# A change to a kernel

A Trainium2 kernel in raw Bass. Each change is traced through the code before it is run; then its result is given, and at the end why.

## The inputs

From the reference program:

~~~python
kernel_name = 'mk_gnn_resnorm_d4_gnn_r64_4f5d85'
~~~

The reference program's inputs, by name, type and shape:

~~~text
x: float32 [100000, 32]
src: int32 [50000]
dst: int32 [50000]
edge_attr_2: float32 [50000, 2]
edge_attr_32: float32 [50000, 32]
node_vec1: float32 [100000, 1]
node_vec1_n2: float32 [100000, 1]
L0_gnn_weight: float32 [25, 32, 32]
L0_gnn_root_weight: float32 [32, 32]
L0_gnn_att_weight: float32 [64]
L0_gnn_bias: float32 [32]
L1_gnn_eps: float32 [5]
L1_gnn_W1: float32 [5, 32, 32]
L1_gnn_b1: float32 [5, 32]
L1_gnn_W2: float32 [5, 32, 32]
L1_gnn_b2: float32 [5, 32]
~~~

## The kernel

This version passes the check below. Parts that the changes do not touch are left out, as marked.

~~~python
from contextlib import ExitStack
# ... lines 2 to 7 stand in the diff
AX_X = mybir.AxisListType.X
P = 128
G = 4
ROW = G * P
NEG_BIG = -2.0 ** 126
# ... lines 13 to 18 stand in the diff
    if not (isinstance(value, int) and value <= 0):
        eng.wait_ge(sem, value)
class Chain:
    def __init__(self, eng, sem, per, first=0):
        self.eng, self.sem, self.per, self.first = eng, sem, per, first
        self.base, self.n = first, 0
    def body(self, number):
        self.base, self.n = self.first + number * self.per, 0
    def step(self, ins):
        ins.then_inc(self.sem, 1)
        self.n += 1
    def wait(self, n=None):
        self.eng.wait_ge(self.sem, self.base + (self.n if n is None else n))
def gnn_program(nc, x, src, dst, edge_attr_2, edge_attr_32, node_vec1, node_vec1_n2,
                spline_w, root_w, att_w, bias, gine_eps, gine_w1, gine_b1, gine_w2, gine_b2, out):
    N, D = x.shape
# ... lines 35 to 38 left out
    B = P // D
    COLS = -(-N // P)
    NT = COLS * P
    LASTP = N - (P - 1) * COLS
# ... lines 43 to 54 left out
    TILES = -(-(MAIN + 1) // (2 * G)) * 2 * G
    NG = TILES // G
# ... lines 57 to 59 left out
    SW = D + 3
    AW = D + 1
# ... lines 62 to 66 left out
    with ExitStack() as ctx:
        def sb(name, shape, dt=F32):
            return ctx.enter_context(nc.sbuf_tensor(name, shape, dt))
        def sem(name):
            return ctx.enter_context(nc.semaphore(name))
        def pair(name):
            return [sem(name + "_0"), sem(name + "_1")]
# ... lines 74 to 78 left out
        src_rel = sb("src_rel", [P, TILES])
        dst_rel = sb("dst_rel", [P, TILES])
        dst_first = sb("dst_first", [P, TILES], I32)
        attr2 = sb("attr2", [P, TILES, 2])
# ... lines 83 to 88 stand in the diff
        att1 = sb("att1", [P, D])
        att2 = sb("att2", [P, D])
        bias_b = sb("bias_b", [P, D])
# ... lines 92 to 103 left out
        xg = [sb(f"xg{k}", [P, G, D]) for k in range(2)]
        src_at = [sb(f"src_at{k}", [P, G], I32) for k in range(2)]
        dst_at = [sb(f"dst_at{k}", [P, G], I32) for k in range(2)]
        first_at = [sb(f"first_at{k}", [P, G], I32) for k in range(2)]
        key_at = [sb(f"key_at{k}", [P, G]) for k in range(2)]
        st = [sb(f"st{k}", [P, G, SW]) for k in range(2)]
        st_new = [sb(f"st_new{k}", [P, G, SW]) for k in range(2)]
        msg = [sb(f"msg{k}", [P, G, D]) for k in range(2)]
        val = [sb(f"val{k}", [P, G, AW]) for k in range(2)]
        tmax = [sb(f"tmax{k}", [P, 2, G]) for k in range(2)]
        expo = [sb(f"expo{k}", [P, 2, G]) for k in range(2)]
        count = [sb(f"count{k}", [P, G]) for k in range(2)]
# ... lines 116 to 121 stand in the diff
            if start is not None:
                at[0] = start
            n = 1
            for s in shape:
                n *= s
            v = arena[:, at[0]:at[0] + n]
            at[0] += n
            assert at[0] <= ARENA
            if len(shape) == 2:
                v = v.rearrange("p (a b) -> p a b", a=shape[0])
            if len(shape) == 3:
# ... lines 133 to 146 stand in the diff
        sq = [cut([CH, D]), cut([CH, D])]
        xT, hT, oT = ([cut([STEP * D]) for _ in range(2)] for _ in range(3))
        scratch = sb("scratch", [P, B, D])
        small = sb("small", [P, 2, 8, CH])
        psum = ctx.enter_context(nc.psum_tensor("psum", [P, 8, 512], F32))
        pool_consts = sem("pool_consts")
        cleared = sem("cleared")
        factors_cleared = sem("factors_cleared")
        pool_turns, sp_turns = sem("pool_turns"), sem("sp_turns")
        edges_in, consts_in, nodes_in, last_stored = sem("edges_in"), sem("consts_in"), sem("nodes_in"), sem("last_stored")
        setup, setup_steps = sem("setup"), sem("setup_steps")
        zeroed = sem("zeroed")
        x_in = pair("x_in")
        turned, turned_sb, mixed, unmixed = sem("turned"), sem("turned_sb"), sem("mixed"), sem("unmixed")
        rooted = sem("rooted")
        init_stored = pair("init_stored")
        e0 = sem("e0_steps")
        rows_at, keys_at, dst_rows_at = sem("rows_at"), sem("keys_at"), sem("dst_rows_at")
        x_got, st_got = pair("x_got"), pair("st_got")
        z_ready, z_turned, z_turned_sb, y_ready = sem("z_ready"), sem("z_turned"), sem("z_turned_sb"), sem("y_ready")
        y_used, t_ready, t_row, max_ready = sem("y_used"), sem("t_ready"), sem("t_row"), sem("max_ready")
# ... lines 168 to 173 stand in the diff
        g_rows_at, g_keys_at, g_firsts_at = sem("g_rows_at"), sem("g_keys_at"), sem("g_firsts_at")
        g_got, attr_in = pair("g_got"), pair("attr_in")
        g_key_row, g_same, g_sent_in, g_relu, g_sum, g_sum_sb = (sem("g_key_row"), sem("g_same"), sem("g_sent_in"),
                                                                 sem("g_relu"), sem("g_sum"), sem("g_sum_sb"))
        agg_sent = pair("agg_sent")
        n_steps = [sem(f"n{l}_steps") for l in range(4)]
        n_in = pair("n_in")
        n_expo_in, n_expo_out, n_share, n_scaled = sem("n_expo_in"), sem("n_expo_out"), sem("n_share"), sem("n_scaled")
        n_y, n_centred, n_squared, n_rstd, n_done = (sem("n_y"), sem("n_centred"), sem("n_squared"), sem("n_rstd"),
                                                     sem("n_done"))
        n_shared = sem("n_shared")
        n_var, n_std = sem("n_var"), sem("n_std")
        n_weighted = sem("n_weighted")
        m_h, m_turned, m_turned_sb, m_hid, m_hid_sb, m_out, m_out_sb, m_back, m_back_used = (
            sem("m_h"), sem("m_turned"), sem("m_turned_sb"), sem("m_hid"), sem("m_hid_sb"), sem("m_out"),
            sem("m_out_sb"), sem("m_back"), sem("m_back_used"))
# ... lines 190 to 199 left out
        def bank(b, width=512):
            return psum[:, b, 0:width]
# ... lines 202 to 237 left out
            for m in range(len(STEPS[1]) - lag, len(STEPS[1])):
                number = CHUNKS * len(STEPS[0]) + m
                yield (number, m % 2, STEPS[1][m], TAIL) if m >= 0 else (number, m % 2, STEPS[0][m], CH)
# ... lines 241 to 251 stand in the diff
            eng.wait_ge(zeroed, 16 * 3)
        def after_initial(eng):
            for s in range(2):
                eng.wait_ge(init_stored[s], 32 * SLOT_USES[s] + 32 * (1 - s))
        def after_states(eng):
            for k in range(2):
                eng.wait_ge(st_sent[k], 16 * G * (NG // 2))
        def after_nodes(eng, l):
            for s in range(2):
                eng.wait_ge(x_stored[s], 16 * SLOT_USES[s] * (l + 1))
        def after_edges(eng, l):
            for k in range(2):
                eng.wait_ge(agg_sent[k], 16 * G * (NG // 2) * l)
# ... lines 265 to 268 left out
        def last_cols(i, s):
            return max(0, min(CH, LASTP - (2 * i + s) * CH)) if isinstance(i, int) else CH
        assert (2 * HALF - 2) * CH <= LASTP < CHUNKS * CH
        def x_loaded(i, s):
            if not isinstance(i, int):
                return 48 * (i + 1)
            return sum(48 if last_cols(m, s) else 32 for m in range(i + 1))
        def in_layer(l, i, s):
# ... lines 277 to 283 stand in the diff
        def _(sp):
            sp.wait_ge(cleared, 1)
            for row, to in ((src, src_row), (dst, dst_row)):
                sp.dma_start(to[:, 0:MAIN], row[0:MAIN * P].rearrange("(p t) -> p t", p=P)).then_inc(edges_in, 16)
                sp.dma_start(to[0:REST, MAIN:MAIN + 1],
# ... lines 289 to 292 left out
            def const(to, of):
                sp.dma_start(to, of).then_inc(consts_in, 16)
# ... lines 295 to 301 left out
            for i in range(K):
                to = w_a[i * D:(i + 1) * D, :, :] if i < B else w_b[:, :, :]
# ... lines 304 to 308 left out
            def load_x(i, s, n):
# ... lines 310 to 313 left out
                to = y[s].rearrange("p c w -> p (c w)")
                sp.dma_start(to[0:HEAD, 0:n * D], x_head[:, ds(c, n * D)]).then_inc(x_in[s], 16)
                sp.dma_start(to[HEAD:P - 1, 0:n * D], x_mid[:, ds(c, n * D)]).then_inc(x_in[s], 16)
                have = last_cols(i, s)
                if have:
                    sp.dma_start(to[P - 1:P, 0:have * D], x_last[:, ds(c, have * D)]).then_inc(x_in[s], 16)
# ... lines 320 to 352 left out
            def load_nodes(l):
                def body(i, s, n):
                    if l == 1:
                        wait(sp, m_h, 2 * i + s - 1)
                    else:
                        wait(sp, n_centred, in_layer(l, i, s) - 1)
                    if l == 0:
                        c = cols(i, s) * SW
                        for t in range(2):
                            sp.dma_start(node_in[s][t][:, 0:n, :].rearrange("p c w -> p (c w)"),
                                         table(state[t], SW)[:, ds(c, n * SW)]).then_inc(n_in[s], 16)
                    else:
                        w = AW if l == 1 else D
                        sp.dma_start(node_in[s][0].rearrange("p c w -> p (c w)")[:, 0:n * w],
                                     table(agg[l], w)[:, ds(cols(i, s) * w, n * w)]).then_inc(n_in[s], 16)
                return body
            def store_nodes(l, i, s, n):
# ... lines 370 to 378 left out
                else:
                    sp.dma_start(out_head[:, ds(c, n * D)], xs_flat[0:HEAD, ds(c, n * D)]).then_inc(out_stored[s], 16)
                    sp.dma_start(out_mid[:, ds(c, n * D)], xs_flat[HEAD:P - 1, ds(c, n * D)]).then_inc(out_stored[s], 16)
# ... lines 382 to 404 left out
            for v, to in ((node_vec1, cj), (node_vec1_n2, ci)):
                for a, b in ((0, HEAD), (HEAD, P - 1)):
                    sp.dma_start(to[a:b, :], v[a * COLS:b * COLS, :].rearrange("(p c) a -> p (c a)", p=b - a)).then_inc(nodes_in, 16)
                sp.dma_start(to[P - 1:P, 0:LASTP], v[(P - 1) * COLS:N, :].rearrange("(p c) a -> p (c a)", p=1)).then_inc(nodes_in, 16)
# ... lines 409 to 417 left out
        def _(pool):
            nc.gpsimd.memset(ident[:, :], 0.0)
            nc.gpsimd.memset(earlier[:, :], 1.0).then_inc(pool_consts, 1)
            nc.gpsimd.iota(spare_i[:, :], [[P, G]], base=TRASH, channel_multiplier=1)
            pool.wait_ge(pool_consts, 1)
# ... lines 423 to 429 stand in the diff
                    nc.gpsimd.indirect_dma_start(to[:, t, :], None, of, bass.IndirectOffsetOnAxis(rows[:, t:t + 1], 0),
                                                 bounds_check=of.shape[0] - 1, oob_is_err=True).then_inc(done, 16)
            def scatter(to, rows, of, done, **add):
                pool.sem_inc(pool_turns, 1)
                for t in range(G):
                    nc.gpsimd.indirect_dma_start(to, bass.IndirectOffsetOnAxis(rows[:, t:t + 1], 0), of[:, t, :], None,
                                                 bounds_check=RT - 1, oob_is_err=True, **add).then_inc(done, 16)
            def gather_x(k):
                gather(xg[k], xt[0], dst_at[k], x_got[k])
            def send_states(i, k):
                pool.wait_ge(st_ready, 2 * i + k + 1)
                pool.wait_ge(first_ready, 2 * i + k + 1)
                scatter(state[k], first_at[k], st_new[k], st_sent[k])
            def body0(i, k):
                pool.wait_ge(rows_at, 2 * i + k + 1)
                wait(pool, st_sent[k], 16 * G * i)
# ... lines 446 to 455 stand in the diff
            after_initial(pool)
            groups(pool, body0)
            send_states(NG // 2 - 1, 1)
            def nodes(l):
# ... lines 460 to 463 left out
                def scale(i, s, n):
# ... lines 465 to 477 left out
                def finish(i, s, n):
                    x_now = xs[:, ds(cols(i, s), n), :]
                    if l != 2:
                        pool.wait_ge(n_rstd, in_layer(l, i, s) + 1)
                        pool.sem_inc(pool_turns, 1)
                        nc.gpsimd.tensor_tensor(x_now, y[s][:, 0:n, :], factor(small[:, s, 7, 0:n], n),
                                                ALU.mult).then_inc(n_done, 1)
                    else:
                        pool.wait_ge(n_done, in_layer(l, i, s) + 1)
                        wait(pool, x_stored[s], 16 * (2 * SLOT_USES[s] + i))
                        nc.gpsimd.tensor_tensor(flat(node_in[s][1], n), x_now, factor(cj[:, ds(cols(i, s), n)], n),
                                                ALU.mult).then_inc(n_weighted, 1)
                def body(i, s, n):
                    if l == 0:
                        scale(i, s, n)
                    if l >= 2 and behind(i, s):
                        scale(*behind(i, s))
                    if before(i, s):
                        finish(*before(i, s))
# ... lines 497 to 503 left out
            def edges(l):
                def get(i, k):
                    pool.wait_ge(g_rows_at, (l - 1) * NG + 2 * i + k + 1)
                    gather(xg[k], xt[l], src_at[k], g_got[k])
                def body(i, k):
                    g = (l - 1) * NG + 2 * i + k
                    pool.wait_ge(g_sum_sb, g + 1)
                    pool.wait_ge(g_firsts_at, g + 1)
                    wait(pool, agg_sent[1 - k], 16 * G * ((l - 1) * (NG // 2) + i + k))
                    scatter(agg[l], first_at[k], sums[k][:, :, 0:AW if l == 1 else D], agg_sent[k], compute_op=ALU.add)
                    if not is_last(i, k, 2):
                        get(i + 1, k)
# ... lines 516 to 528 left out
        def _(act):
            copy = nc.scalar.copy
            def turned_x(i, s, n):
                for step, k, c, n in steps_at(i, s, n, 0):
# ... lines 533 to 535 left out
                    copy(xT[k][0:rows, 0:wide], psum[0:rows, k, 0:wide]).then_inc(turned_sb, 1)
            act.wait_ge(setup, 1)
            def stage_dst(i, k):
                copy(dst_at[k][:, :], dst_row[:, ds((2 * i + k) * G, G)]).then_inc(dst_rows_at, 1)
            def stage_keys(i, k, key, done):
                copy(key_at[k][:, :], key[:, ds((2 * i + k) * G, G)]).then_inc(done, 1)
            def stage_src(i, k, done):
                copy(src_at[k][:, :], src_row[:, ds((2 * i + k) * G, G)]).then_inc(done, 1)
            for k in range(2):
                stage_dst(0, k)
# ... lines 546 to 584 stand in the diff
                    q = in_layer(l, i, s)
                    act.wait_ge(n_centred, q + 1)
                    wait(act, n_var, q - 1)
                    nc.scalar.activation(sq[s][:, 0:n, :], y[s][:, 0:n, :], ACT.Square, scale=D ** -0.5).then_inc(n_squared, 1)
# ... lines 589 to 592 left out
                def turn(step, k, c, n):
# ... lines 594 to 596 left out
                    copy(xT[k][0:rows, 0:wide], psum[0:rows, k, 0:wide]).then_inc(m_turned_sb, 1)
# ... lines 598 to 609 left out
                def body(i, s, n):
                    if before(i, s):
                        deviation(*before(i, s))
                    if l == 0:
                        act.wait_ge(n_expo_in, 2 * i + s + 1)
                        v = small[:, s, 0:2, 0:n]
                        nc.scalar.activation(v, v, ACT.Exp).then_inc(n_expo_out, 1)
                    square(i, s, n)
# ... lines 618 to 643 left out
            def edges(l):
# ... lines 645 to 647 left out
                def body(i, k):
                    g = (l - 1) * NG + 2 * i + k
                    act.wait_ge(g_got[k], 16 * G * ((l - 1) * (NG // 2) + i + 1))
                    if not is_last(i, k, 2):
                        act.wait_ge(g_key_row, g + 1)
                        act.wait_ge(g_same, g + 1)
                        prepare(i + 1, k)
                    if l == 1:
                        act.wait_ge(g_sent_in, g + 1)
                        wait(act, g_sum, g - 1)
                        nc.scalar.activation(val[k][:, :, 0:D], xg[k][:, :, :], ACT.Relu).then_inc(g_relu, 1)
                    wait(act, agg_sent[k], 16 * G * ((l - 1) * (NG // 2) + i))
                    if l > 1:
                        copy(first_at[k][:, :], dst_first[:, ds((2 * i + k) * G, G)]).then_inc(g_firsts_at, 1)
                    act.wait_ge(g_sum, g + 1)
                    w = AW if l == 1 else D
                    copy(sums[k][:, :, 0:w], bank(6 + k, G * w).rearrange("p (t w) -> p t w", w=w)).then_inc(g_sum_sb, 1)
# ... lines 665 to 673 left out
        def _(pe):
            pe.wait_ge(pool_consts, 2)
            pe.wait_ge(setup, 2)
            def turn_x(step, k, c, n, s):
                rows, wide = sizes(n, c)
                wait(pe, turned_sb, step - 1)
                for b in range(0, wide, P):
                    last = nc.tensor.transpose(psum[0:rows, k, b:b + P],
                                               y[s].rearrange("p c w -> p (c w)")[:, c * D + b:c * D + b + rows],
                                               ident[:, :])
                last.then_inc(turned, 1)
            def mix_x(step, k, c, n):
# ... lines 686 to 688 left out
                for b in range(0, wide, P):
                    o = psum[:, 2 + k, b // P * (P + B):(b // P + 1) * (P + B)]
                    last = nc.tensor.matmul(o, xT[k][0:rows, b:b + P], root[0:rows, :], start=True, stop=True)
                last.then_inc(mixed, 1)
# ... lines 693 to 700 left out
                mix_x(*st_)
            def rows_of(to, column):
                for t in range(G):
# ... lines 704 to 714 stand in the diff
                    nc.tensor.transpose(psum[:, 2, t * P:(t + 1) * P],
                                        z[:, t, 0:B, :].rearrange("p k d -> p (k d)"), ident[:, :])
                    last = nc.tensor.transpose(psum[0:D, 3, t * P:(t + 1) * P], z[:, t, B, :], ident[:, :])
                last.then_inc(z_turned, 1)
            def spline0(i, k):
                g = 2 * i + k
                pe.wait_ge(z_turned_sb, g + 1)
                wait(pe, y_used, g)
                for t in range(G):
                    o = psum[:, 4 + t // 2, t % 2 * K * D:(t % 2 + 1) * K * D]
                    nc.tensor.matmul(o, zt_a[:, t * P:(t + 1) * P], w_a[:, :, :].rearrange("p j o -> p (j o)"),
                                     start=True, stop=False)
                    last = nc.tensor.matmul(o, zt_b[0:D, t * P:(t + 1) * P],
                                            w_b[:, :, :].rearrange("p j o -> p (j o)"), start=False, stop=True)
                last.then_inc(y_ready, 1)
            def logits0(i, k):
                g = 2 * i + k
# ... lines 732 to 759 stand in the diff
                    g = (l - 1) * NG + 2 * i + k
                    pe.wait_ge(g_keys_at, g + 1)
                    wait(pe, g_same, g - 1)
                    rows_of(bank(k), key_at[k]).then_inc(g_key_row, 1)
                def body(i, k):
                    g = (l - 1) * NG + 2 * i + k
                    if not is_last(i, k, 1):
                        prepare(i + k, 1 - k)
                    pe.wait_ge(g_same, g + 1)
                    if l == 1:
                        pe.wait_ge(g_relu, g + 1)
# ... lines 771 to 777 stand in the diff
            def turn(step, k, c, n, s):
                rows, wide = sizes(n, c)
                wait(pe, m_turned_sb, step - 1)
                for b in range(0, wide, P):
                    last = nc.tensor.transpose(
                        psum[0:rows, k, b:b + P],
                        node_in[s][1].rearrange("p c w -> p (c w)")[:, c * D + b:c * D + b + rows], ident[:, :])
                last.then_inc(m_turned, 1)
# ... lines 786 to 797 left out
            def turn_back(step, k, c, n):
# ... lines 799 to 801 left out
                for b in range(0, wide, P):
                    last = nc.tensor.transpose(psum[:, 6 + k, b:b + rows], oT[k][0:rows, b:b + P],
                                               ident[0:rows, 0:rows])
                last.then_inc(m_back, 1)
# ... lines 806 to 823 left out
        def _(dve):
# ... lines 825 to 835 left out
            dve.wait_ge(pool_consts, 2)
            for row, key in ((src_row, src_key), (dst_row, dst_key)):
                v.tensor_copy(key[:, :], row[:, :])
            link(v.tensor_copy(spare[:, :], spare_i[:, :]))
            for row, key in ((src_row, src_key), (dst_row, dst_key)):
# ... lines 841 to 846 stand in the diff
                                     key[:, :].rearrange("p (n t) -> p n t", t=G),
                                     spare[:, :].unsqueeze(1).to_broadcast([P, NG, G]), ALU.subtract))
                link(v.scalar_tensor_tensor(out=rel[:, :], in0=key[:, :], scalar=0.0, in1=rel[:, :],
                                            op0=ALU.is_ge, op1=ALU.mult))
# ... lines 851 to 878 left out
            link(v.tensor_scalar(p4, p4, float(K - 1), 0.0, ALU.mult, ALU.max))
            link(v.tensor_scalar(p4, p4, float(K - 1), None, ALU.min))
            up = zt_a[:, 0:TILES]
            for d in range(2):
                for n in range(K):
                    link(v.tensor_scalar(up, attr2[:, :, d], -1.0, float(n + 1), ALU.mult, ALU.add))
                    link(v.tensor_scalar(hat[d][:, :, n], attr2[:, :, d], float(1 - n), None, ALU.add))
# ... lines 886 to 893 stand in the diff
                    v.tensor_tensor(t, count[k][:, :], spare[:, :], ALU.add)
                v.tensor_tensor(to[0], count[k][:, :], spare[:, :], ALU.add).then_inc(done, 1)
            def count_earlier(k):
# ... lines 897 to 903 stand in the diff
            def knots0(i, k):
                g = 2 * i + k
                dve.wait_ge(x_got[k], 16 * G * (i + 1))
                wait(dve, z_turned, g)
                h = hat[0][:, ds(g * G, G), :]
                v.tensor_tensor(z, xg[k][:, :, :].unsqueeze(2).to_broadcast([P, G, K, D]),
# ... lines 910 to 924 stand in the diff
                h = hat[1][:, ds(g * G, G), :]
                for b in range(2):
                    last = v.tensor_tensor(
                        ty[:, 2 * b:2 * b + 2, :, :],
                        psum[:, 4 + b, 0:2 * K * D].rearrange("p (t j o) -> p t j o", t=2, j=K),
                        h[:, 2 * b:2 * b + 2, :].unsqueeze(3).to_broadcast([P, 2, K, D]), ALU.mult)
                last.then_inc(y_used, 1)
                dve.wait_ge(y_used, g + 1)
                c.step(v.tensor_reduce(msg[k][:, :, :], ty.rearrange("p t j o -> p t o j"), AX_X, ALU.add))
                c.wait()
                c.step(v.tensor_tensor(lw, msg[k][:, :, :], att2[:, :].unsqueeze(1).to_broadcast([P, G, D]), ALU.mult))
# ... lines 936 to 947 stand in the diff
            def body0(i, k):
                g = 2 * i + k
                ahead = not is_last(i, k, 1)
# ... lines 951 to 957 stand in the diff
                old_max, new_max = st[k][:, :, 1], st_new[k][:, :, 1]
                c.step(v.tensor_tensor(u, u, st[k][:, :, 0].unsqueeze(1).to_broadcast([P, 2, G]), ALU.add))
                c.wait()
                c.step(v.scalar_tensor_tensor(out=u, in0=u, scalar=SLOPE, in1=u, op0=ALU.mult, op1=ALU.max))
                c.wait()
                c.step(v.tensor_tensor(new_max, u[:, 1, :], old_max, ALU.max))
                v.tensor_copy(st_new[k][:, :, 0], st[k][:, :, 0])
# ... lines 965 to 997 stand in the diff
            groups(dve, body0)
            def nodes(l):
                c = Chain(dve, n_steps[l], N_STEPS[l])
                def front(i, s, n, halfway):
# ... lines 1002 to 1006 left out
                    if l == 0:
# ... lines 1008 to 1012 left out
                        v.tensor_tensor(sm(1), b[:, :, 1], sm(2), ALU.subtract).then_inc(n_expo_in, 1)
# ... lines 1014 to 1023 left out
                        v.tensor_tensor(sm(3), sm(1), sm(2), ALU.mult).then_inc(n_share, 1)
# ... lines 1025 to 1076 left out
                def body(i, s, n):
                    c.body(2 * i + s)
                    if l == 1 and not (isinstance(i, int) and 2 * i + s + 2 > CHUNKS):
                        mlp_input(i + 1, s, TAIL if isinstance(i, int) and i == HALF - 1 else CH)
                    last = before(i, s)
                    if last:
                        variance(*last)
                    front(i, s, n, lambda: last and back(*last))
                    assert c.n == N_STEPS[l]
# ... lines 1086 to 1093 left out
            for f in (cj, ci):
                last = v.memset(f[P - 32:P, LASTP:COLS], 0.0)
            last.then_inc(factors_cleared, 1)
            for k in range(2):
                v.memset(val[k][:, :, D], 1.0)
            def edges(l):
                nonlocal c
                c = Chain(dve, ge[l], 2)
                def body(i, k):
                    c.body(2 * i + k)
                    g = (l - 1) * NG + 2 * i + k
                    dve.wait_ge(g_key_row, g + 1)
                    wait(dve, g_sum, g - 1)
                    for a in range(G):
                        w = (a + 1) * P
                        last = v.tensor_scalar(same[k][:, a, 0:w], bank(k)[:, 0:w], key_at[k][:, a:a + 1], None,
                                               ALU.is_equal)
                    last.then_inc(g_same, 1)
                    if l == 1:
                        dve.wait_ge(attr_in[k], attr_loaded(i, k))
                        dve.wait_ge(g_got[k], 16 * G * (i + 1))
                        v.tensor_tensor(xg[k][:, :, :], xg[k][:, :, :], attr[k][:, :, :], ALU.add).then_inc(g_sent_in, 1)
                        dve.wait_ge(g_same, g + 1)
                        count_earlier(k)
# ... lines 1118 to 1124 stand in the diff
                edges(l)
                after_edges(dve, l)
                nodes(l)
# ... lines 1128 to 1146 left out
    for i, (shape, dtype) in enumerate(_OUTS):
# ... lines 1148 to 1153 left out
~~~

## The check

Each version is built for the chip and then run in the instruction-level simulator with its race detector on. The run must end, and the outputs must be finite and agree with the reference within bounds. A version can fail by a data race, a semaphore race, a deadlock, NaN or inf, wrong values, a read of memory that it has not written, or a refusal by the build. The simulator fills memory that was never written with NaN and refuses most reads of bytes that still belong to an earlier tile.

## Change 1, to the kernel above

~~~diff
--- before.py
+++ after.py
@@ -2,6 +2,7 @@
 import concourse.bass as bass
 from concourse import mybir
 F32 = mybir.dt.float32
+BF16 = mybir.dt.bfloat16
 I32 = mybir.dt.int32
 ALU = mybir.AluOpType
 ACT = mybir.ActivationFunctionType
@@ -13,6 +14,7 @@
 SLOPE = 0.2
 LN_EPS = 1e-5
 DEN_EPS = 1e-16
+PARTS = 3
 def ds(start, size):
     return bass.ds(start, size)
 def wait(eng, sem, value):
@@ -83,6 +85,8 @@
         hat = [sb("hat0", [P, TILES, K]), sb("hat1", [P, TILES, K])]
         ident = sb("ident", [P, P])
         earlier = sb("earlier", [P, ROW])
+        earlier_own = sb("earlier_own", [P, P], BF16)
+        one16 = sb("one16", [P, 1], BF16)
         spare_i = sb("spare_i", [P, G], I32)
         spare = sb("spare", [P, G])
         root = sb("root", [P, P + B])
@@ -116,6 +120,7 @@
         attr = [sb(f"attr{k}", [P, G, D]) for k in range(2)]
         sums = [sb(f"sums{k}", [P, G, AW]) for k in range(2)]
         ARENA = 15168
+        ZERO0 = 1048
         arena = sb("arena", [P, ARENA])
         at = [0]
         def cut(shape, start=None):
@@ -133,14 +138,21 @@
                 v = v.rearrange("p (a b c) -> p a b c", a=shape[0], b=shape[1])
             return v
         same = [cut([G, ROW], 0), cut([G, ROW])]
-        apart = cut([G, ROW])
-        junk = cut([sum(range(1, G + 1)) * P])
+        same16 = [cut([G * ROW // 2], k * G * ROW).bitcast(BF16).rearrange("p (a b) -> p a b", a=G) for k in range(2)]
+        apart = cut([G * ROW // 2], 2 * G * ROW).bitcast(BF16).rearrange("p (a b) -> p a b", a=G)
+        key_sb = cut([ROW])
+        own = cut([G * P // 2]).bitcast(BF16).rearrange("p (a b) -> p a b", a=G)
+        rest = cut([G, AW])
+        parts = cut([G * PARTS * AW // 2]).bitcast(BF16).rearrange("p (a c w) -> p a c w", a=G, c=PARTS)
+        products = cut([sum(range(1, G + 1)) * P])
+        logits16 = products[:, 0:G * ROW // 2].bitcast(BF16).rearrange("p (a b) -> p a b", a=G)
         z = cut([G, K, D])
         ty = cut([G, K, D])
         zt_a = cut([ROW])
         zt_b = cut([ROW])
         lw = cut([G, D])
-        ZERO = 1048
+        assert at[0] <= ARENA - ZERO0
+        ZERO = ZERO0
         zeros = cut([ZERO], ARENA - ZERO)
         node_in = [[cut([CH, SW], 0), cut([CH, SW])], [cut([CH, SW]), cut([CH, SW])]]
         y = [cut([CH, D]), cut([CH, D])]
@@ -168,6 +180,7 @@
         key_row, apart_ready, same_ready = sem("key_row"), sem("apart_ready"), sem("same_ready")
         expo_in, expo_out, val_ready, sum_ready, st_ready = (sem("expo_in"), sem("expo_out"), sem("val_ready"),
                                                              sem("sum_ready"), sem("st_ready"))
+        key_copied, own_ready, count_ready = sem("key_copied"), sem("own_ready"), sem("count_ready")
         first_ready = sem("first_ready")
         st_sent = pair("st_sent")
         ge = [None] + [sem(f"e{l}_steps") for l in (1, 2, 3)]
@@ -241,11 +254,12 @@
         def groups(eng, body):
             body(0, 0)
             body(0, 1)
-            with eng.Fori(1, NG // 2 - 1) as i:
+            with eng.Fori(1, NG // 2 - 2) as i:
                 body(i, 0)
                 body(i, 1)
-            body(NG // 2 - 1, 0)
-            body(NG // 2 - 1, 1)
+            for i in (NG // 2 - 2, NG // 2 - 1):
+                body(i, 0)
+                body(i, 1)
         def is_last(i, k, ahead):
             return isinstance(i, int) and 2 * i + k + ahead >= NG
         def after_zeroing(eng):
@@ -277,7 +291,7 @@
             return l * (CHUNKS + 1) + 2 * i + s
         def attr_loaded(i, k):
             return 16 * (i + 1) + 16 * is_last(i, k, 1)
-        E0_STEPS = 8
+        E0_STEPS = 12
         N_STEPS = (10, 2, 3, 3)
         block = ctx.enter_context(nc.Block())
         @block.sync
@@ -423,7 +437,9 @@
             nc.gpsimd.affine_select(out=ident[:, :], in_=ident[:, :], compare_op=ALU.not_equal, fill=1.0,
                                     base=0, pattern=[[-1, P]], channel_multiplier=1)
             nc.gpsimd.affine_select(out=earlier[:, ROW - P:ROW], in_=earlier[:, ROW - P:ROW], compare_op=ALU.is_gt,
-                                    fill=0.0, base=0, pattern=[[-1, P]], channel_multiplier=1).then_inc(pool_consts, 1)
+                                    fill=0.0, base=0, pattern=[[-1, P]], channel_multiplier=1)
+            nc.gpsimd.affine_select(out=key_sb[:, 0:P], in_=earlier[:, 0:P], compare_op=ALU.is_gt,
+                                    fill=0.0, base=0, pattern=[[1, P]], channel_multiplier=-1).then_inc(pool_consts, 1)
             def gather(to, of, rows, done):
                 pool.sem_inc(pool_turns, 1)
                 for t in range(G):
@@ -446,10 +462,11 @@
                 gather(st[k], state[k], src_at[k], st_got[k])
                 if not (isinstance(i, int) and 2 * i + k == 0):
                     send_states(i - 1 + k, 1 - k)
-                if not is_last(i, k, 2):
-                    pool.wait_ge(dst_rows_at, 2 * i + k + 3)
-                    pool.wait_ge(z_ready, 2 * i + k + 1)
-                    gather_x(k)
+                for ahead in (2, 3) if isinstance(i, int) and 2 * i + k == 0 else (3,):
+                    if not is_last(i, k, ahead):
+                        pool.wait_ge(dst_rows_at, 2 * i + k + ahead + 1)
+                        pool.wait_ge(z_ready, 2 * i + k + ahead - 1)
+                        gather_x((k + ahead) % 2)
             for k in range(2):
                 pool.wait_ge(dst_rows_at, k + 1)
                 gather_x(k)
@@ -546,39 +563,51 @@
                 stage_keys(0, k, src_key, keys_at)
                 stage_src(0, k, rows_at)
             chunks(act, turned_x)
-            def ahead0(i, k):
+            def turned0(i, k):
                 g = 2 * i + k
                 act.wait_ge(z_turned, g + 1)
                 wait(act, y_ready, g)
                 copy(zt_a, bank(2))
                 copy(zt_b[0:D, :], psum[0:D, 3, :]).then_inc(z_turned_sb, 1)
+            def key_row0(i, k):
+                g = 2 * i + k
+                act.wait_ge(key_row, g + 1)
+                wait(act, apart_ready, g)
+                copy(key_sb, bank(0)).then_inc(key_copied, 1)
             def same0(i, k):
                 g = 2 * i + k
                 act.wait_ge(apart_ready, g + 1)
                 wait(act, sum_ready, g - 1)
                 for a in range(G):
-                    last = nc.scalar.activation(same[k][:, a, 0:(a + 1) * P], apart[:, a, 0:(a + 1) * P],
+                    last = nc.scalar.activation(same16[k][:, a, :], apart[:, a, :],
                                                 ACT.Identity, bias=one[:, 0:1], scale=-1.0 / NEG_BIG)
                 last.then_inc(same_ready, 1)
             def body0(i, k):
                 g = 2 * i + k
+                if not is_last(i, k, 3):
+                    act.wait_ge(z_ready, g + 2)
+                    stage_dst(i + 1 + k, 1 - k)
                 if not is_last(i, k, 2):
-                    act.wait_ge(z_ready, g + 1)
                     act.wait_ge(apart_ready, g + 1)
                     act.wait_ge(key_row, g + 1)
-                    stage_dst(i + 1, k)
                     stage_keys(i + 1, k, src_key, keys_at)
-                if not is_last(i, k, 1):
-                    ahead0(i + k, 1 - k)
                 act.wait_ge(expo_in, g + 1)
                 nc.scalar.activation(expo[k][:, :, :], expo[k][:, :, :], ACT.Exp).then_inc(expo_out, 1)
                 if not is_last(i, k, 2):
                     stage_src(i + 1, k, rows_at)
+                    turned0(i + 1, k)
                 if not is_last(i, k, 1):
                     same0(i + k, 1 - k)
+                if not is_last(i, k, 2):
+                    key_row0(i + 1, k)
             after_initial(act)
-            ahead0(0, 0)
+            turned0(0, 0)
+            key_row0(0, 0)
+            act.wait_ge(z_ready, 1)
+            stage_dst(1, 0)
+            turned0(0, 1)
             same0(0, 0)
+            key_row0(0, 1)
             groups(act, body0)
             def nodes(l):
                 def square(i, s, n):
@@ -704,11 +733,13 @@
                     last = nc.tensor.transpose(to[:, t * P:(t + 1) * P], column[:, t:t + 1].to_broadcast([P, P]),
                                                ident[:, :])
                 return last
+            def keys0(i, k):
+                g = 2 * i + k
+                pe.wait_ge(keys_at, g + 1)
+                wait(pe, key_copied, g)
+                rows_of(bank(0), key_at[k]).then_inc(key_row, 1)
             def turn0(i, k):
                 g = 2 * i + k
-                pe.wait_ge(keys_at, g + 1)
-                wait(pe, apart_ready, g)
-                rows_of(bank(0), key_at[k]).then_inc(key_row, 1)
                 pe.wait_ge(z_ready, g + 1)
                 wait(pe, z_turned_sb, g)
                 for t in range(G):
@@ -732,28 +763,50 @@
                 pe.wait_ge(t_ready, g + 1)
                 wait(pe, max_ready, g)
                 rows_of(bank(1), tmax[k][:, 0, :]).then_inc(t_row, 1)
-            def sum_shared(k, v, w, done):
+            def count0(i, k):
+                g = 2 * i + k
+                pe.wait_ge(own_ready, g + 1)
+                wait(pe, st_ready, g - 1)
+                for a in range(G):
+                    o = psum[:, 6 + k, 500 + a:501 + a]
+                    for b in range(a):
+                        nc.tensor.matmul(o, same16[k][:, b, a * P:(a + 1) * P], one16[:, :], start=(b == 0), stop=False)
+                    last = nc.tensor.matmul(o, own[:, a, :], one16[:, :], start=(a == 0), stop=True)
+                last.then_inc(count_ready, 1)
+            def sum_shared(k, matrices, v, w, done):
                 for a in range(G):
                     for b in range(a, G):
-                        last = nc.tensor.matmul(psum[:, 6 + k, a * w:(a + 1) * w], same[k][:, b, a * P:(a + 1) * P],
-                                                v[:, b, 0:w], start=(b == a), stop=(b == G - 1))
+                        last = nc.tensor.matmul(psum[:, 6 + k, a * w:(a + 1) * w], matrices[:, b, a * P:(a + 1) * P],
+                                                v(b), start=(b == a), stop=(b == G - 1))
                 last.then_inc(done, 1)
-            def body0(i, k):
-                g = 2 * i + k
-                ahead = not is_last(i, k, 1)
-                if ahead:
-                    turn0(i + k, 1 - k)
-                    spline0(i + k, 1 - k)
+            def sum0(i, k):
+                g = 2 * i + k
                 pe.wait_ge(val_ready, g + 1)
                 pe.wait_ge(same_ready, g + 1)
-                wait(pe, st_ready, g - 1)
-                sum_shared(k, val[k], AW, sum_ready)
-                if ahead:
+                pe.wait_ge(first_ready, g + 1)
+                sum_shared(k, same16[k], lambda b: parts[:, b, :, :].rearrange("p c w -> p (c w)"),
+                           PARTS * AW, sum_ready)
+            def body0(i, k):
+                if not is_last(i, k, 1):
                     logits0(i + k, 1 - k)
+                if not is_last(i, k, 2):
+                    turn0(i + 1, k)
+                sum0(i, k)
+                if not is_last(i, k, 2):
+                    spline0(i + 1, k)
+                if not is_last(i, k, 1):
+                    count0(i + k, 1 - k)
+                if not is_last(i, k, 2):
+                    keys0(i + 1, k)
             after_initial(pe)
+            keys0(0, 0)
             turn0(0, 0)
             spline0(0, 0)
+            turn0(0, 1)
             logits0(0, 0)
+            spline0(0, 1)
+            count0(0, 0)
+            keys0(0, 1)
             groups(pe, body0)
             def edges(l):
                 def prepare(i, k):
@@ -771,7 +824,8 @@
                     else:
                         pe.wait_ge(g_got[k], 16 * G * ((l - 1) * (NG // 2) + i + 1))
                     wait(pe, g_sum_sb, g - 1)
-                    sum_shared(k, val[k] if l == 1 else xg[k], AW if l == 1 else D, g_sum)
+                    of = val[k] if l == 1 else xg[k]
+                    sum_shared(k, same[k], lambda b: of[:, b, :], AW if l == 1 else D, g_sum)
                 after_nodes(pe, l - 1)
                 prepare(0, 0)
                 groups(pe, body)
@@ -841,6 +895,8 @@
                 v.tensor_scalar(row[:, :], key[:, :], 0.0, None, ALU.max)
             v.memset(one[:, :], 1.0)
             v.memset(ln_eps[:, :], LN_EPS)
+            v.memset(one16[:, :], 1.0)
+            v.tensor_copy(earlier_own[:, :], key_sb[:, 0:P])
             link(v.memset(zeros, 0.0))
             for key, rel in ((src_key, src_rel), (dst_key, dst_rel)):
                 link(v.tensor_tensor(rel[:, :].rearrange("p (n t) -> p n t", t=G),
@@ -886,8 +942,8 @@
                     link(v.tensor_tensor(hat[d][:, :, n], hat[d][:, :, n], up, ALU.min))
                 link(v.tensor_scalar(hat[d][:, :, :], hat[d][:, :, :], 0.0, None, ALU.max))
             c = Chain(dve, e0, 0)
-            def first_edges(k, rel, to, done):
-                c.step(v.scalar_tensor_tensor(out=count[k][:, :], in0=count[k][:, :], scalar=0.0, in1=rel,
+            def first_edges(k, counts, rel, to, done):
+                c.step(v.scalar_tensor_tensor(out=count[k][:, :], in0=counts, scalar=0.0, in1=rel,
                                               op0=ALU.is_equal, op1=ALU.mult))
                 c.wait()
                 for t in to[1:]:
@@ -897,7 +953,7 @@
                 for a in range(G):
                     w = (a + 1) * P
                     at = a * (a + 1) // 2 * P
-                    last = v.tensor_tensor_reduce(out=junk[:, at:at + w], in0=same[k][:, a, 0:w],
+                    last = v.tensor_tensor_reduce(out=products[:, at:at + w], in0=same[k][:, a, 0:w],
                                                   in1=earlier[:, ROW - w:ROW], scale=1.0, scalar=0.0,
                                                   op0=ALU.mult, op1=ALU.add, accum_out=count[k][:, a:a + 1])
                 c.step(last)
@@ -910,15 +966,19 @@
                                 h.unsqueeze(3).to_broadcast([P, G, K, D]), ALU.mult).then_inc(z_ready, 1)
             def apart0(i, k):
                 g = 2 * i + k
-                dve.wait_ge(key_row, g + 1)
+                dve.wait_ge(key_copied, g + 1)
                 wait(dve, same_ready, g)
                 for a in range(G):
-                    last = v.tensor_scalar(apart[:, a, :], bank(0), key_at[k][:, a:a + 1], NEG_BIG,
+                    last = v.tensor_scalar(apart[:, a, :], key_sb, key_at[k][:, a:a + 1], NEG_BIG,
                                            ALU.not_equal, ALU.mult)
                 last.then_inc(apart_ready, 1)
-            def earlier0(i, k):
-                dve.wait_ge(same_ready, 2 * i + k + 1)
-                count_earlier(k)
+            def own0(i, k):
+                g = 2 * i + k
+                dve.wait_ge(same_ready, g + 1)
+                wait(dve, count_ready, g)
+                for a in range(G):
+                    last = v.tensor_tensor(own[:, a, :], same16[k][:, a, a * P:(a + 1) * P], earlier_own[:, :], ALU.mult)
+                last.then_inc(own_ready, 1)
             def message0(i, k):
                 g = 2 * i + k
                 dve.wait_ge(y_ready, g + 1)
@@ -936,12 +996,13 @@
                 c.wait()
                 v.tensor_reduce(tmax[k][:, 0, :], lw, AX_X, ALU.add).then_inc(t_ready, 1)
             def first0(i, k):
+                dve.wait_ge(count_ready, 2 * i + k + 1)
                 wait(dve, st_sent[k], 16 * G * i)
-                dve.wait_ge(t_row, 2 * i + k + 1)
-                first_edges(k, src_rel[:, ds((2 * i + k) * G, G)], [first_at[k][:, :]], first_ready)
+                first_edges(k, psum[:, 6 + k, 500:500 + G], src_rel[:, ds((2 * i + k) * G, G)],
+                            [first_at[k][:, :]], first_ready)
             def max0(i, k):
                 for a in range(G):
-                    last = v.tensor_tensor_reduce(out=apart[:, a, :], in0=apart[:, a, :], in1=bank(1), scale=1.0,
+                    last = v.tensor_tensor_reduce(out=logits16[:, a, :], in0=apart[:, a, :], in1=bank(1), scale=1.0,
                                                   scalar=NEG_BIG, op0=ALU.add, op1=ALU.max,
                                                   accum_out=tmax[k][:, 1, a:a + 1])
                 last.then_inc(max_ready, 1)
@@ -951,7 +1012,7 @@
                 j, o = i + k, 1 - k
                 c.body(g)
                 if ahead:
-                    knots0(j, o)
+                    message0(j, o)
                 dve.wait_ge(st_got[k], 16 * G * (i + 1))
                 dve.wait_ge(max_ready, g + 1)
                 u = tmax[k][:, :, :]
@@ -965,33 +1026,47 @@
                 c.wait()
                 v.tensor_tensor(expo[k][:, 0, :], u[:, 0, :], new_max, ALU.subtract)
                 v.tensor_tensor(expo[k][:, 1, :], old_max, new_max, ALU.subtract).then_inc(expo_in, 1)
+                if not is_last(i, k, 2):
+                    knots0(i + 1, k)
                 if ahead:
-                    dve.wait_ge(max_ready, g + 1)
                     apart0(j, o)
                 dve.wait_ge(expo_out, g + 1)
-                wait(dve, sum_ready, g - 1)
+                wait(dve, sum_ready, g)
                 v.tensor_tensor(val[k][:, :, 0:D], msg[k][:, :, :],
                                 expo[k][:, 0, :].unsqueeze(2).to_broadcast([P, G, D]), ALU.mult)
-                v.tensor_copy(val[k][:, :, D], expo[k][:, 0, :]).then_inc(val_ready, 1)
+                c.step(v.tensor_copy(val[k][:, :, D], expo[k][:, 0, :]))
+                c.wait()
+                c.step(v.tensor_copy(parts[:, :, 0, :], val[k][:, :, :]))
+                c.wait()
+                c.step(v.tensor_tensor(rest, val[k][:, :, :], parts[:, :, 0, :], ALU.subtract))
+                c.wait()
+                c.step(v.tensor_copy(parts[:, :, 1, :], rest))
+                c.wait()
+                v.tensor_tensor(parts[:, :, 2, :], rest, parts[:, :, 1, :], ALU.subtract).then_inc(val_ready, 1)
+                if ahead:
+                    dve.wait_ge(t_row, g + 2)
+                    dve.wait_ge(max_ready, g + 1)
                 c.step(v.tensor_tensor(st_new[k][:, :, 2:SW], st[k][:, :, 2:SW],
                                        expo[k][:, 1, :].unsqueeze(2).to_broadcast([P, G, AW]), ALU.mult))
                 if ahead:
-                    earlier0(j, o)
+                    max0(j, o)
+                    own0(j, o)
                 dve.wait_ge(sum_ready, g + 1)
+                c.step(v.tensor_reduce(rest, bank(6 + k, G * PARTS * AW).rearrange(
+                    "p (t c w) -> p t w c", t=G, c=PARTS), AX_X, ALU.add))
                 c.wait()
-                v.tensor_tensor(st_new[k][:, :, 2:SW], st_new[k][:, :, 2:SW],
-                                bank(6 + k, G * AW).rearrange("p (t w) -> p t w", w=AW), ALU.add).then_inc(st_ready, 1)
+                v.tensor_tensor(st_new[k][:, :, 2:SW], st_new[k][:, :, 2:SW], rest, ALU.add).then_inc(st_ready, 1)
                 if ahead:
-                    message0(j, o)
                     first0(j, o)
-                    max0(j, o)
+                    assert c.n == E0_STEPS or is_last(i, k, 2), c.n
             after_initial(dve)
             c.per = 0
             knots0(0, 0)
+            knots0(0, 1)
+            message0(0, 0)
             apart0(0, 0)
-            earlier0(0, 0)
-            message0(0, 0)
-            c.wait()
+            own0(0, 0)
+            dve.wait_ge(t_row, 1)
             first0(0, 0)
             max0(0, 0)
             c.first, c.per = c.n, E0_STEPS
@@ -1118,7 +1193,7 @@
                         c.wait()
                         wait(dve, agg_sent[k], 16 * G * i)
                         cs = ds((2 * i + k) * G, G)
-                        first_edges(k, dst_rel[:, cs], [first_at[k][:, :], dst_first[:, cs]], g_firsts_at)
+                        first_edges(k, count[k][:, :], dst_rel[:, cs], [first_at[k][:, :], dst_first[:, cs]], g_firsts_at)
                 after_nodes(dve, l - 1)
                 groups(dve, body)
             for l in (1, 2, 3):
~~~

### Trace

1. Hunks in order.
   - BF16, `PARTS = 3`, `earlier_own`, `one16`.
   - Arena recut: `same16[k]` over `same[k]`; bf16 `apart`; `key_sb`, `own`, `rest`, `parts`, `products`, `logits16`.
   - Semaphores `key_copied`, `own_ready`, `count_ready`.
   - `groups` unrolls two last trips. `E0_STEPS` 8 to 12.
   - Pool: third `affine_select` into `key_sb`; x gathers three groups ahead.
   - ACT: `turned0`, `key_row0`, full-width `same0`.
   - PE: `keys0`, `count0` into bank 6+k columns 500..503, `sum0` over three parts.
   - DVE: `own0`, split into `parts`, `max0` into `logits16`, new order.
   - Edge layers: `sum_shared` and `first_edges` take extra arguments.

2. Arena. `z[:, t, 0:B, :]` plus `z[:, t, B, :]` suggests K = B+1; with D = 32, B = 4, K = 5, AW = 33. Then `same` fills 0..4096, `apart` to 5120, `key_sb` 5632, `own` 5888, `rest` 6020, `parts` 6218, `products` 7498, `z` 8138, `ty` 8778, `zt_a` 9290, `zt_b` 9802, `lw` 9930. `assert at[0] <= ARENA - ZERO0` is 9930 against 14120. `logits16` needs 1024 of the 1280 in `products`. All starts are whole fp32 words, so the bf16 views are aligned. Growth outside the arena is about 258 bytes a partition.

3. Is `key_sb[:, 0:P]` overwritten before `v.tensor_copy(earlier_own...)`? The pool's increment now sits on the last select, and DVE waits `pool_consts` 2. The x loads target `y`, after four `[CH, SW]` node tiles; CH is not printed. CH = 48, STEP = 12 fills 15168 exactly (6720 + 3072 + 3072 + 2304), putting `y` at 6720, above 5248. ACT's own write of `key_sb` follows `act.wait_ge(setup, 1)`. No printed overlap remains.

4. Mask direction. The select keeps j − p > 0, so `own[p, j]` marks p earlier than j. As the stationary operand it is transposed: output m sums p < m in the tile. For b < a, `same16[k][:, b, a*P:(a+1)*P]` counts the earlier tiles. This needs columns right of the diagonal, which `apart[:, a, :]` and the widened `same0` now fill. The values −2^126, 0 and 1 are exact in bf16.

5. PSUM bits. In `count0`, tile a = 0 starts on `own`; a > 0 starts at b = 0. The Trainium skill's PSUM page says a first matmul clears the bits of the whole bank on the quadrants it writes, so open groups that each start there must not interleave. Each column's group finishes before the next begins. The sums take 4·3·33 = 396 columns, below 500, and `sum0` waits `first_ready`, after DVE has read the counts. `count0` for g waits `st_ready` g−1, which is the reader of group g−2 in that bank. No pair shares a bank unordered.

6. Prologue as a wait graph.
   - PE: `keys0(0,0)`, `turn0`, `spline0`, `turn0(0,1)`, `logits0(0,0)`, `spline0(0,1)`, `count0(0,0)`, `keys0(0,1)`.
   - DVE: `knots0(0,1)` waits `z_turned` 1, which PE gives first. `message0` needs `y_ready` 1, `apart0` `key_copied` 1, `own0` `same_ready` 1, then `t_row` 1 and `count_ready` 1.
   - ACT: `turned0(0,1)` needs `z_turned` 2 and `y_ready` 1; `same0(0,0)` needs `apart_ready` 1; `key_row0(0,1)` needs `key_row` 2, following `count0`, which needs `own_ready` 1, which needs the earlier `same0`.
   The graph has no cycle.

7. Trip g = 0. DVE `message0(0,1)` needs `y_ready` 2, done in the prologue. `knots0(1,0)` needs `x_got[0]` 128: pool's ahead = 2 gather waits `dst_rows_at` 3 (ACT prologue) and `z_ready` 1. Pool's ahead = 3 waits `dst_rows_at` 4, staged at the top of ACT body 0. PE `turn0(1,0)` needs `z_ready` 3, before DVE waits on `expo_out`. ACT `turned0(1,0)` needs that turn, then `same0(0,1)` feeds `own0`, then `count0(0,1)`, `keys0(1,0)`, `key_row0(1,0)`. `sum0(0,0)` needs only `val_ready`, `same_ready`, `first_ready` 1. Trip 0 completes.

8. Middle trip g. Pool body g gathers group g+3 into parity (k+3)%2 after `z_ready` g+2, so group g+1 has left that `xg`; ACT stages `dst_at` under the same count. `first0(g+1)` needs the scatter of group g−1, which pool body g sends after `st_ready` g, reached in DVE body g−1. At the end, g = NG−3 is the last to pass `is_last(…, 2)`, staging NG−1; g = NG−4 the last for ahead 3. The extra unrolled trip makes these tests concrete integers.

9. Does `max0` read `apart` before `apart0` lands, now that it precedes `own0` and its `same_ready` wait? VectorE's automatic per-op drain alone does not make such a read safe. Between them stand steps 6 to 9 of the chain with `c.wait()` on each; those ops follow `apart0` on a strict FIFO, so a later completion carries the earlier one. Its bank 1 input is covered by `dve.wait_ge(t_row, g + 2)`.

10. Reuse. `apart0` waits `same_ready` g, and `max0`'s earlier read is under `max_ready`. `own0` waits `count_ready` g. `parts` waits `sum_ready` g. `rest` is rewritten only after `sum_ready` g+1, which implies `val_ready`. `key_sb` waits `apart_ready` g. `same16[k]` waits `sum_ready` g−1. `tmax[o]` column 0 is rewritten after `t_row` of a later group. Every one has a matching count.

11. Steps per body: message 2, max chain 3, `val` 1, `parts` 3, `st_new` 1, reduce 1, `first_edges` 1: twelve, equal to `E0_STEPS`. The final body omits message but its base is absolute, and all earlier bodies gave twelve.

12. Operands. Both matmul sides are bf16 with fp32 PSUM output. `first_edges` and `max0` each take one PSUM tensor. The three-way bf16 split keeps about fp32 accuracy. `max0` has a bf16 element output but an fp32 accumulator; a rounded maximum would shift numerator and denominator alike. Whether the builder objects is not stated by the Trainium skill.

13. Weighing: no step ended in a fault. The riskiest access is `max0` reading `apart` ahead of `own0`, closed by the chain's waits after `apart0`; next is the count columns, closed by `pe.wait_ge(first_ready, g + 1)`. Residual risk lies in unprinted setup lines. The forecast is that the run ends with matching values.

Verdict before the run: it passes the check (chance of passing: 80 in 100).

### Result

The version passed the check.

## Why change 1 passed

A near version failed with a data race:

~~~text
RaceCondition: Single-core race (core 0)
WRITE(arena) without proper synchronization with prior op READ(arena) which is Activation instruction #90, but this WRITE is only synchronized with Activation instructions through #86.
Prior Instruction I-2352 : ACT Activation wait:S[apart_ready]>=2 out=[dt.bfloat16@arena_set+4096:[[30336, 128], [1, 512]]] in=[dt.bfloat16@arena_set+8192:[[30336, 128], [1, 512]], dt.float32@one_set:[[1, 128], [1, 1]], 0.000000000000000000000000000000000000011754943508222875, 0] func=ActivationFunctionType.Identity 
[cut]
~~~

From that version to this one:

~~~diff
--- before.py
+++ after.py
@@ -146,4 +146,5 @@
         parts = cut([G * PARTS * AW // 2]).bitcast(BF16).rearrange("p (a c w) -> p a c w", a=G, c=PARTS)
         products = cut([sum(range(1, G + 1)) * P])
+        logits16 = products[:, 0:G * ROW // 2].bitcast(BF16).rearrange("p (a b) -> p a b", a=G)
         z = cut([G, K, D])
         ty = cut([G, K, D])
@@ -1002,5 +1003,5 @@
             def max0(i, k):
                 for a in range(G):
-                    last = v.tensor_tensor_reduce(out=apart[:, a, :], in0=apart[:, a, :], in1=bank(1), scale=1.0,
+                    last = v.tensor_tensor_reduce(out=logits16[:, a, :], in0=apart[:, a, :], in1=bank(1), scale=1.0,
                                                   scalar=NEG_BIG, op0=ALU.add, op1=ALU.max,
                                                   accum_out=tmax[k][:, 1, a:a + 1])
@@ -1045,4 +1046,5 @@
                 if ahead:
                     dve.wait_ge(t_row, g + 2)
+                    dve.wait_ge(max_ready, g + 1)
                 c.step(v.tensor_tensor(st_new[k][:, :, 2:SW], st[k][:, :, 2:SW],
                                        expo[k][:, 1, :].unsqueeze(2).to_broadcast([P, G, AW]), ALU.mult))
~~~

The weak place is the reuse of `apart`. For one group, `same0` on ACT reads `apart` to make `same16[k]`, while `max0` on DVE reads it with `bank(1)`. Both come after `apart0` and neither waits for the other, and in the new order `max0(j, o)` stands before `own0(j, o)`, whose `dve.wait_ge(same_ready, g + 1)` is the first DVE wait on that ACT read.

The near version had `max0` write its result in place, `out=apart[:, a, :]`. Its message names an ACT Identity after `apart_ready` 2, so group 1, reading 1024 bytes at `arena_set+8192`, the first of `apart`'s four blocks. A WRITE to the arena was synchronized only through Activation #86, while the read is #90. The writer is not named; it is likely `max0(0, 1)`, run in DVE body g = 0 before `own0(0, 1)`.

This version writes `out=logits16[:, a, :]`, a view of `products`, which no other e0 line printed uses. ACT and DVE then both only read `apart`. Its next writer, `apart0`, has `wait(dve, same_ready, g)`. The rewrite of `logits16` comes after the previous `max0` by the `dve.wait_ge(max_ready, g + 1)` that already stands earlier in the same DVE body; the added line repeats that wait. The rule, that a write must be ordered after an earlier read on another engine, comes from the message.

On a chip. No chip run of this version is shown, and a pass in the simulator leaves that open.

The trace in hindsight. The forecast was right. The decisive place was only half closed. Step 9 asks only whether `max0` reads `apart` before `apart0` lands; the ACT read of the same bytes, and why `out=logits16` removes the conflict, go unexamined. Step 10 does cover the rewrite by `apart0`.

Step 7 holds in "`turn0(1,0)` needs `z_ready` 3, before DVE waits on `expo_out`": `knots0(1, 0)`, which gives that count, precedes that wait. Steps 4, 5 and 11 recount correctly: 4·3·33 = 396, and 2+3+1+3+1+1+1 = 12.

Steps 2 and 3 rest on guesses for K, CH and STEP, whose lines are left out. The pass settles the doubt about low-precision output in step 12, for the builder only.

To carry over. When a reordering moves an in-place update ahead of a wait, list every engine that still reads those bytes and check that the update writes elsewhere or waits for each of them.
